# A change to a kernel

A Trainium2 kernel in raw Bass. Each change is traced through the code before it is run; then its result is given, and at the end why.

## The inputs

From the reference program:

~~~python
kernel_name = 'mk_cond_resid_d2_seqx_r4_e79b26'
~~~

The reference program's inputs, by name, type and shape:

~~~text
x: float32 [2, 1024, 256]
cond_1024: float32 [2, 256]
L0_cond_W_in: float32 [256, 256]
L0_cond_b_in: float32 [256]
L0_cond_Wih0: float32 [768, 256]
L0_cond_Whh0: float32 [768, 256]
L0_cond_bih0: float32 [768]
L0_cond_bhh0: float32 [768]
L0_cond_Wih1: float32 [768, 256]
L0_cond_Whh1: float32 [768, 256]
L0_cond_bih1: float32 [768]
L0_cond_bhh1: float32 [768]
L0_cond_W_out: float32 [256, 256]
L0_cond_b_out: float32 [256]
L0_cond_W_gate: float32 [256, 256]
L0_cond_b_gate: float32 [256]
L1_cond_router_W: float32 [512, 8]
L1_cond_router_bias: float32 [8]
L1_cond_w1: float32 [256, 512]
L1_cond_w3: float32 [256, 512]
L1_cond_w2: float32 [512, 256]
L1_cond_W1e: float32 [8, 256, 256]
L1_cond_W2e: float32 [8, 256, 256]
~~~

## The kernel

This version passes the check below. Parts that the changes do not touch are left out, as marked.

~~~python
from contextlib import ExitStack
import concourse.bass as bass
from concourse import mybir
from concourse.alu_op_type import AluOpType as ALU
ACT = mybir.ActivationFunctionType
AX = mybir.AxisListType
F32 = mybir.dt.float32
P = 128
B, T, D = 2, 1024, 256
KT = D // P
NQ = 4
U = D // NQ
UB = U // 32
NGATE = 4
CH = 16
ROWS = CH * B
GROUPS = 6 * [8 * CH] + [7 * CH, 5 * CH, 4 * CH]
LAG = CH + 3
SHORT = 56 * CH
ELT = 4
ROW = 2 + UB * ELT
STEP = B * ROW
HS, E, HE = 512, 8, 256
TB = 512
TG = max(GROUPS) * B
SH = HS // P
UNITS = [("s", i) for i in range(SH)] + [("e", i) for i in range(E)]
def places_biases(t):
    return CH <= t < T - CH
def r_first(l, t):
    s = t + LAG * l
    return s % CH not in ((0, 4, 8, 12) if s >= SHORT else (4, 12))
def projection_pieces(l):
    return {4: 0, 12: 1} if l == 0 else {0: 0, 1: 1}
def mixing_pieces():
    free = [s for s in range(1, GROUPS[0]) if s % CH > 2]
    pieces = [(i, q, kt) for i in range(KT, KT * B * T // TB) for q in range(2) for kt in range(KT)]
    return dict(zip(free, pieces))
class Mixture:
    def __init__(self, first, steps, window):
        self.first, self.end, self.steps, self.window = first, first + steps, steps, window
        self.begin = self.end + LAG + 5
        self.sparse = window >= GROUPS[0]
        self.pieces = range(2 if steps > 5 * CH else 1)
        self.y_done = f"y{KT - 1}{self.pieces[-1]}"
        self.ops = {k: [] for k in ("pe", "act", "dve")}
        self.when, self.value, self.engine = {}, {}, {}
    def add(self, engine, name, waits, issue, beside=False, even=False):
        last = self.ops[engine][-1][0] if self.ops[engine] else -1
        gap = lambda w: 2 if engine == "pe" and self.engine[w] != "pe" else 0 if engine != "pe" and self.engine[w] == "pe" else 1
        h = max([self.when[w] + gap(w) for w in waits] + [last + (0 if beside else 1)])
        while self.busy(engine, h) or even and self.sparse and h % 2:
            h += 1
# ... lines 54 to 57 left out
    def busy(self, engine, h):
        j, part = (h // 2 + self.begin) % CH, h % 2
        if engine == "pe":
            return j in projection_pieces(part ^ 1) or part == 1 and (self.sparse or self.window > 5 * CH and j % 8 != 6)
        if engine == "act":
            return ((j - LAG) if part else j) % CH == 2 or self.sparse and part == 1
        return (j, part) in ((13, 0), (1, 1), (2, 1)) or self.sparse and (j, part) == (14, 0)
    def half(self, name):
        return self.when[name] // self.window
    def total(self, engine, half):
        return sum(1 for n, e in self.engine.items() if e == engine and self.half(n) == half)
    def past_half(self, engine, half):
        mine = [o for o in self.ops[engine] if o[0] // self.window == half]
        late = [k for k, o in enumerate(mine) if any(self.half(w) != half for w in o[2])]
        if late or half == 0:
            k = max(late, default=0)
            return half, k + 1, mine[k][0]
        before = [o for o in self.ops[engine] if o[0] // self.window == half - 1]
        return half - 1, len(before), before[-1][0]
    def past_slot(self, half):
        return max(max(self.past_half(k, half)[2] for k in self.ops), half * self.window) // 2
def gru_moe_kernel(nc, a, out):
    with ExitStack() as ctx:
        def sb(name, *shape):
            return ctx.enter_context(nc.sbuf_tensor(name, list(shape), F32))
        def sem(name):
            return ctx.enter_context(nc.semaphore(name))
        w_in = sb("w_in", P, KT, D)
        w_x = [sb(f"w_x{l}", P, KT, NQ, 3 * U) for l in range(2)]
        w_h = [sb(f"w_h{l}", P, KT, NQ, 3 * U) for l in range(2)]
        biases = [sb(f"biases{l}", P, NGATE * U) for l in range(2)]
        w_out = sb("w_out", P, KT, D)
        w_gate = sb("w_gate", P, KT, D)
        w_r = sb("w_r", P, 2 * KT, 32)
# ... lines 92 to 95 left out
        w_2e = sb("w_2e", P, E, KT, D)
        b_in = sb("b_in", P, KT)
        b_out = sb("b_out", P, KT)
        b_gate = sb("b_gate", P, KT)
        b_r = sb("b_r", P, 1)
        cond = sb("cond", P, KT, B)
        ones = sb("ones", P, ROWS)
        x_t = sb("x_t", P, KT, T * B)
        mixed = sb("mixed", P, KT, T * B + ROWS)
        hist = sb("hist", P, KT, ROWS + T * B)
        w_b = [hist[:, 0, l * NQ * NGATE * U:(l + 1) * NQ * NGATE * U].rearrange("p (q u) -> p q u", q=NQ) for l in range(2)]
        in_bias = sb("in_bias", P, KT, B)
        gate_th = sb("gate_th", P, KT, B)
        gate1 = sb("gate1", P, KT, B)
        b_gate_half = sb("b_gate_half", P, KT)
        r_bias = sb("r_bias", P, B)
        stage = [sb(f"stage{l}", P, KT, ROWS) for l in range(2)]
        cells = [sb(f"cells{l}", P, CH * STEP) for l in range(2)]
        factors = [sb(f"factors{l}", P, STEP) for l in range(2)]
# ... lines 115 to 119 left out
        NB = TG // 32
# ... lines 121 to 139 left out
        banks = [ctx.enter_context(nc.psum_tensor(f"bank{i}", [P, 512], F32)) for i in range(8)]
        r_sums = [[banks[l][:, p * U:(p + 1) * U] for p in range(2)] for l in range(2)]
        sums = [[banks[2 + l][:, p * NGATE * U:(p + 1) * NGATE * U] for p in range(2)] for l in range(2)]
        acc = banks[4][:, :].rearrange("p (m n) -> p m n", m=KT)
        ups = [banks[5 + i][:, :].rearrange("p (m n) -> p m n", n=TG) for i in range(2)]
        SCAN = 2 * 3 * ROWS * UB
        n_scan = [banks[7][:, SCAN + 3 * B * UB * l:SCAN + 3 * B * UB * (l + 1)] for l in range(2)]
        n_first = [banks[7][:, 3 * ROWS * UB * l:3 * ROWS * UB * (l + 1)].rearrange("p (r b e) -> p r b e", b=UB, e=3) for l in range(2)]
        s_ld = sem("s_ld")
        s_xld = [sem(f"s_xld{i}") for i in range(B * T // TB)]
        s_bld = sem("s_bld")
        s_wld = [sem(f"s_wld{l}") for l in range(2)]
        s_mld = sem("s_mld")
        s_set = sem("s_set")
        s_pad = sem("s_pad")
        s_rld = sem("s_rld")
        s_bias = sem("s_bias")
        s_zero = sem("s_zero")
        s_mps = sem("s_mps")
        s_cps = sem("s_cps")
        s_mix = sem("s_mix")
        s_gate = sem("s_gate")
        s_stg = sem("s_stg")
        s_bps = sem("s_bps")
        s_bsb = sem("s_bsb")
        s_x0 = sem("s_x0")
        s_hist = sem("s_hist")
        KINDS = ("r", "pe", "turn", "for_n", "n", "for_h", "h", "pool", "bias", "x", "xn", "go")
        sets = [[{k: sem(f"s_{k}{l}_{p}") for k in KINDS} for p in range(2)] for l in range(2)]
        m_sets = [{k: sem(f"m_{k}_{p}") for k in ("pe", "dve", "act", "out", "go")} for p in range(2)]
        def numbers(semaphores):
            nums = [s.num for s in semaphores.values()]
            assert nums == list(range(nums[0], nums[0] + len(nums)))
            return range(nums[0], nums[0] + len(nums))
        first_loads = [(w_in, "w_in"), (b_in, "b_in"), (cond, "cond"), (w_gate, "w_gate"), (b_gate, "b_gate")]
        gru_loads = [[(w_x[l], f"w_x{l}"), (w_h[l], f"w_h{l}")] for l in range(2)]
        late_loads = [(w_out, "w_out"), (w_1, "w_1"), (w_3, "w_3"), (w_2, "w_2"), (w_1e, "w_1e"), (w_2e, "w_2e"),
                      (b_out, "b_out")]
        NTB = B * T // TB
        def load_x(sp, nb):
            sp.dma_start(x_t[:, :, nb * TB:(nb + 1) * TB], a["x_t"][:, :, nb * TB:(nb + 1) * TB]).then_inc(s_xld[nb], 16)
        def own_rows(j):
            return slice(B * j, B * j + B)
        def cell_part(ap, e):
            return ap.rearrange("p (r x) -> p r x", x=ROW)[:, :, 2 + e::ELT]
        def step_rows(l, j):
            return cells[l][:, j * STEP:(j + 1) * STEP]
        def step_cells(l, j, first=2):
            return cells[l][:, j * STEP + first:(j + 1) * STEP - 2 + first]
        def held(l):
            return cell_part(cells[l][:], 1).rearrange("p r k -> p k r")
        def state_tile(l, j, kt):
            return held(l)[:, kt, 0:B * (j + 1)]
        def schedule(s0, n):
            for s in range(s0, s0 + n):
                yield s, (s if s < T else None), (s - LAG if 0 <= s - LAG < T else None)
        def by_columns(pe, ps, w, x, start, stop):
            for g in range(NQ):
                strip = slice(32 * g, 32 * g + 32)
                mm = pe.matmul(ps[strip], w[:, strip], x, start=start, stop=stop, tile_position=(0, 32 * g),
                               skip_group_check=True)
            return mm
        def by_quarters(pe, ps, w, x, start, stop):
            for g in range(NQ):
                mm = pe.matmul(ps[32 * g:32 * g + 32], w, x, start=start, stop=stop, tile_position=(0, 32 * g),
                               skip_group_check=True)
            return mm
        def feature_tile(w, m):
            return w[:, m * P:(m + 1) * P]
        def mix_input(pe, i, q, kt):
            nb, m = divmod(i, KT)
            if q == kt == 0:
                if m == 0:
                    pe.wait_ge(s_xld[nb], 16)
                if i >= 3:
                    pe.wait_ge(s_mix, B * (i - 2))
            at = TB // 2 * q
            mm = by_columns(pe, banks[4 + i % 3][:, at:at + TB // 2], feature_tile(w_in[:, kt], m),
                            x_t[:, kt, nb * TB + at:nb * TB + at + TB // 2], q == kt == 0, kt == KT - 1)
            if q == 1 and kt == KT - 1:
                mm.then_inc(s_mps, 1)
        def place_biases(pe, l):
            for p in range(2):
                for g in range(NQ):
                    strip = slice(32 * g, 32 * g + 32)
                    pe.matmul(sums[l][p][strip], ones[:, :], w_b[l][:, g, :], start=p == 0, stop=False,
                              tile_position=(0, 32 * g), skip_group_check=True)
                    mm = pe.matmul(r_sums[l][p][strip], ones[:, :], w_b[l][:, g, 2 * U:3 * U], start=p == 0, stop=False,
                                   tile_position=(0, 32 * g), skip_group_check=True)
            mm.then_inc(s_bps, 1)
        def project_all(pe, l, p, kt):
            for g in range(NQ):
                mm = pe.matmul(sums[l][p][32 * g:32 * g + 32, U:], stage[l][:, kt, :], w_x[l][:, kt, g, :],
                               start=False, stop=False, tile_position=(0, 32 * g), skip_group_check=True)
            return mm
        def recur(pe, l, t):
            p, j = t // CH % 2, t % CH
            s = sets[l][p]
            if j:
                pe.wait_ge(s["h"], j)
            elif t >= CH:
                pe.wait_ge(sets[l][1 - p]["h"], CH)
            if j == 0:
                pe.wait_ge(sets[l][1 - p]["xn"], 1)
            if j == CH - 1 and (l == 0 or t < T - 1):
                pe.wait_ge(s["go"], 1)
            if r_first(l, t):
                for kt in range(KT):
                    for g in range(NQ):
                        mm = pe.matmul(r_sums[l][p][32 * g:32 * g + B * (j + 1)], state_tile(l, j, kt), w_h[l][:, kt, g, 2 * U:],
                                       start=False, stop=False, tile_position=(0, 32 * g), skip_group_check=True)
                mm.then_inc(s["r"], 1)
            if j == 3 and places_biases(t):
                pe.wait_ge(s["bias"], 1)
            width = 2 * U if r_first(l, t) else 3 * U
            for kt in range(KT):
                for g in range(NQ):
                    mm = pe.matmul(sums[l][p][32 * g:32 * g + B * (j + 1), 0:width], state_tile(l, j, kt), w_h[l][:, kt, g, 0:width],
                                   start=False, stop=False, tile_position=(0, 32 * g), skip_group_check=True)
            mm.then_inc(s["pe"], 1)
        def project_at(pe, l, s, staged):
            kt = projection_pieces(l)[s % CH]
            p = s // CH % 2
            t = s if l == 0 else s - 1 - LAG
            if kt == 0:
                pe.wait_ge(sets[0][p]["pool"], staged)
                if l == 1 and s // CH == 1:
                    pe.wait_ge(s_wld[1], 16 * len(gru_loads[1]))
                if t >= CH:
                    pe.wait_ge(sets[l][p]["bias"], 1)
            if t >= 0:
                pe.wait_ge(sets[l][p]["turn"], 2 * (t % CH) + 2)
            mm = project_all(pe, l, 1 - p, kt)
            if kt == KT - 1:
                mm.then_inc(sets[l][p]["x"], 1)
        def pe_slots(pe, s0, n, base):
            for s, t0, t1 in schedule(s0, n):
                j = s % CH
                if t0 is not None:
                    recur(pe, 0, t0)
                if s in MIXING:
                    mix_input(pe, *MIXING[s])
                if j in projection_pieces(1) and CH <= s < T + CH:
                    project_at(pe, 1, s, 1)
                mixture_at(pe, "pe", s, 0, base)
                if t1 is not None:
                    recur(pe, 1, t1)
                if j in projection_pieces(0) and s < T - CH:
                    project_at(pe, 0, s, 2)
                mixture_at(pe, "pe", s, 1, base)
        def blocks(ap):
            return ap.rearrange("p (b i) -> p b i", i=32)
        def take_r(v, l, p):
            v.tensor_copy(r_sums[l][p], sums[l][p][:, 2 * U:3 * U])
        def take_n(v, l, p):
            v.transpose(n_second[l][p][:, :, :, 2].rearrange("p i b -> p b i"),
                        blocks(sums[l][p][:, 3 * U:])).then_inc(sets[l][1 - p]["xn"], 1)
        def dve_turn_r(v, l, t):
            p, j = t // CH % 2, t % CH
# ... lines 299 to 305 left out
            if j == CH - 1 and t < T - 1:
                v.wait_ge(s["go"], 1)
            v.transpose(r_pre[l][:].rearrange("p i b -> p b i"), blocks(at)).then_inc(s["turn"], 1)
        def dve_turn_nz(v, l, t):
            p, j = t // CH % 2, t % CH
            s = sets[l][p]
            v.wait_ge(s["pe"], j + 1)
            if j == 0:
                v.wait_ge(sets[l][1 - p]["xn"], 1)
            v.transpose(n_first[l][:, :, :, 2].rearrange("p i b -> p b i"), blocks(sums[l][p][:, 0:U])).then_inc(s["for_n"], 1)
            v.transpose(z_pre[l][:].rearrange("p i b -> p b i"), blocks(sums[l][p][:, U:2 * U])).then_inc(s["turn"], 1)
        def dve_n(v, l, t):
            p, j = t // CH % 2, t % CH
            s = sets[l][p]
            own = own_rows(j)
            v.wait_ge(s["for_n"], 2 * (j + 1))
            v.tensor_tensor_scan(n_scan[l], n_first[l][:, own].rearrange("p i b e -> p (i b e)"),
                                 n_second[l][p][:, own].rearrange("p i b e -> p (i b e)"), 0.0, ALU.mult, ALU.add)\
                .then_inc(s["n"], 1)
        def dve_h(v, l, t):
            p, j = t // CH % 2, t % CH
            s = sets[l][p]
            v.wait_ge(s["for_h"], 2 * (j + 1))
            if j == CH // 2:
                v.wait_ge(s["pool"], 1)
            v.tensor_tensor_scan(step_cells(l, (j + 1) % CH, 0), factors[l][:, 2:], step_cells(l, j), 0.0, ALU.mult, ALU.add)\
                .then_inc(s["h"], 1)
        def dve_slots(v, s0, n, base):
            for s, t0, t1 in schedule(s0, n):
# ... lines 335 to 348 left out
                    if j == 14 and t0 < T - CH:
                        take_n(v, 0, 1 - p)
                mixture_at(v, "dve", s, 0, base)
                if t0 is not None:
                    dve_h(v, 0, t0)
                if t1 is not None:
                    dve_turn_r(v, 1, t1)
                    dve_turn_nz(v, 1, t1)
                if t1 is not None:
                    dve_n(v, 1, t1)
                if CH <= s < T + CH and j == 1:
# ... lines 360 to 364 left out
        def act_r(act, l, t):
            p, j = t // CH % 2, t % CH
            s = sets[l][p]
            own = own_rows(j)
            act.wait_ge(s["turn"], 2 * j + 1)
            if j == CH - 1 and t < T - 1:
                act.wait_ge(s["go"], 1)
            act.activation(n_second[l][p][:, own, :, 0], r_pre[l][:, own], ACT.Tanh, scale=0.5).then_inc(s["for_n"], 1)
        def act_zn(act, l, t):
            p, j = t // CH % 2, t % CH
            s = sets[l][p]
            act.wait_ge(s["turn"], 2 * j + 2)
            act.activation(cell_part(factors[l][:], 2), z_pre[l][:, own_rows(j)], ACT.Tanh, scale=0.5)
            act.wait_ge(s["n"], j + 1)
            n = n_scan[l].rearrange("p (i b e) -> p i b e", i=B, e=3)[:, :, :, 2:]
            to = step_rows(l, j).rearrange("p (i x) -> p i x", x=ROW)[:, :, 2:].rearrange("p i (b e) -> p i b e", e=ELT)[:, :, :, 0::2]
            act.activation(to, n.to_broadcast([P, B, UB, 2]), ACT.Tanh).then_inc(s["for_h"], 1)
            if j == 2 and places_biases(t):
                act.activation(sums[l][1 - p], biases[l][:], ACT.Identity).then_inc(s["bias"], 1)
        def mixed_tanh(act, i, b):
            nb, m = divmod(i, KT)
            if b == 0:
                act.wait_ge(s_mps, i + 1)
            act.activation(mixed[:, m, nb * TB + b:(nb + 1) * TB:B], banks[4 + i % 3][:, b::B], ACT.Tanh,
                           bias=in_bias[:, m, b:b + 1]).then_inc(s_mix, 1)
        def act_slots(act, s0, n, base):
            for s, t0, t1 in schedule(s0, n):
                done = MIXING[s - 1][0] if s - 1 in MIXING and MIXING[s - 1][1:] == (1, KT - 1) else None
                if t0 is not None:
                    act_r(act, 0, t0)
                if t0 is not None:
                    act_zn(act, 0, t0)
                if done is not None:
                    mixed_tanh(act, done, 0)
                mixture_at(act, "act", s, 0, base)
                if t1 is not None:
                    act_r(act, 1, t1)
                    act_zn(act, 1, t1)
                if done is not None:
                    mixed_tanh(act, done, 1)
                mixture_at(act, "act", s, 1, base)
        def pool_await(pool, l, t):
            p, j = t // CH % 2, t % CH
            if j:
                pool.wait_ge(sets[l][p]["h"], j)
            elif t:
                pool.wait_ge(sets[l][1 - p]["go"], 1)
                pool.wait_ge(sets[l][1 - p]["h"], CH)
        def pool_half(pool, l, t):
            p, j = t // CH % 2, t % CH
            pool.tensor_scalar(cell_part(step_rows(l, j), 3), cell_part(step_rows(l, j), 1), 0.5, None, ALU.mult)\
                .then_inc(sets[l][p]["for_h"], 1)
        HALF = ROWS // 2
        def copy_first(pool, to, l):
            pool.tensor_copy(to[:, :, 0:HALF], held(l)[:, :, B:HALF + B])
        def copy_second(pool, to, l, done):
            pool.tensor_copy(to[:, :, HALF:ROWS - B], held(l)[:, :, HALF + B:])
            pool.tensor_copy(to[:, :, ROWS - B:], held(l)[:, :, 0:B]).then_inc(done, 1)
        def gate_history(pool, mix, piece, done):
            kt, b = divmod(piece, B)
            rows = hist[:, kt, ROWS + mix.first * B + b:ROWS + mix.end * B:B]
            gated = pool.tensor_scalar(rows, rows, gate1[:, kt, b:b + 1], None, ALU.mult)
            if piece == KT * B - 1:
                gated.then_inc(done, 1)
        def pool_slots(pool, s0, n, base):
            for s, t0, t1 in schedule(s0, n):
# ... lines 431 to 435 left out
                if t0 is not None:
# ... lines 437 to 439 left out
                    if j == CH // 2:
                        copy_first(pool, stage[1][:], 0)
                    if j == 0:
                        if c % (TB // ROWS) == TB // ROWS - 1 and c < T // CH - 1:
                            pool.wait_ge(s_mix, B * KT * ((c + 1) * ROWS // TB + 1))
                        pool.tensor_copy(stage[0][:], mixed[:, :, bass.ds(base + (c + 1) * ROWS, ROWS)])\
                            .then_inc(sets[0][p]["pool"], 1)
                if t1 is not None:
# ... lines 448 to 452 left out
                    if t1 % CH == 0:
                        now = sets[1][t1 // CH % 2]["pool"]
                        copy_second(pool, hist[:, :, t1 * B:t1 * B + ROWS], 1, now)
                    for mix in mixtures:
                        if 0 <= t1 - mix.end < KT * B:
                            done = sets[1][mix.end // CH % 2]["pool"]
                            if t1 == mix.end:
                                pool.wait_ge(done, 1)
                            gate_history(pool, mix, t1 - mix.end, done)
                if s == T + LAG:
                    pool.wait_ge(sets[1][1]["h"], CH)
                    copy_second(pool, hist[:, :, T * B:T * B + ROWS], 1, s_hist)
                    pool.wait_ge(s_hist, 1)
                    for piece in range(KT * B):
                        gate_history(pool, mixtures[-1], piece, s_hist)
        def sp_slots(sp, s0, n, base):
            for s, t0, t1 in schedule(s0, n):
                for l, t in ((0, t0), (1, t1)):
                    if t is not None and t % CH == 0:
                        p = t // CH % 2
                        now = sets[l][p]
                        sp.wait_ge(now["pe"], 1)
                        sp.wait_ge(now["turn"], 1)
                        sp.wait_ge(now["for_n"], 2)
                        sp.wait_ge(now["for_h"], 2)
                        sp.wait_ge(now["pool"], 2 - l)
                        sp.sem_clear(numbers(sets[l][1 - p]))
                        sp.sem_inc(now["go"], 1)
# ... lines 481 to 484 left out
                for half in range(2):
                    if m != mix.past_slot(half):
                        continue
                    for k in mix.ops:
                        in_set, count, _ = mix.past_half(k, half)
                        sp.wait_ge(m_sets[in_set][k], count)
                    sp.sem_clear(numbers(m_sets[1 - half]))
                    sp.sem_inc(m_sets[half]["go"], 1)
                if m == mix.when[mix.y_done] // 2:
                    wait_for(sp, mix, mix.y_done)
                    sp.dma_start(out[:, :, mix.first * B:mix.end * B], y[:, :, 0:n]).then_inc(m_sets[1]["out"], 16)
                    sp.wait_ge(m_sets[1]["out"], 16)
        mixtures = [Mixture(sum(GROUPS[:g]), n, (GROUPS + GROUPS[-1:])[g + 1]) for g, n in enumerate(GROUPS)]
        def in_window(s):
            for mix in mixtures:
                if mix.begin <= s < mix.begin + mix.window:
                    return mix
        def before(mix):
            return mixtures[mixtures.index(mix) - 1]
        def wait_for(eng, mix, name):
            eng.wait_ge(m_sets[mix.half(name)][mix.engine[name]], mix.value[name])
        def mixture_at(eng, engine, s, part, base):
            mix = in_window(s)
            if mix is None:
                return
            h = (s - mix.begin) * 2 + part
            for at, name, waits, issue in mix.ops[engine]:
                if at != h:
                    continue
                for w in waits:
                    wait_for(eng, mix, w)
                half = h // mix.window
                if name == "out00" and mix is mixtures[0]:
                    eng.wait_ge(s_mld, 16 * (len(late_loads) + NQ))
                    eng.wait_ge(s_mix, B * NTB * KT)
                if name == "out00" and mix is not mixtures[0]:
                    eng.wait_ge(m_sets[1]["dve"], before(mix).value[before(mix).y_done])
                if name == "out00":
                    eng.wait_ge(sets[1][mix.end // CH % 2]["pool"] if mix is not mixtures[-1] else s_hist, 2)
                if mix.value[name] == mix.total(engine, half) and not (mix is mixtures[-1] and half == 1):
                    eng.wait_ge(m_sets[half]["go"], 1)
                issue(eng, mix.first * B).then_inc(m_sets[half][engine], 1)
        def product(ps, w, x, start, stop):
            return lambda pe, col: by_columns(pe, ps, w, x, start, stop)
        TILES = dict(x2=x2, y=y, mid=mid, score_th=score_th, scores=scores, c_all=c_all)
        BLOCKS = dict(by_tok=by_tok, top=top, rest=rest, equal=equal, lead=lead, mask=mask, sel=sel, denom=denom, big=big,
                      recip=recip, tie=tie, comb=comb)
        def views(n):
            cut = {k: t[..., 0:n] for k, t in TILES.items()}
            cut.update((k, t[:, :, 0:n // 32] if k == "by_tok" else t[:, 0:n // 32]) for k, t in BLOCKS.items())
            cut.update(acc=acc[:, :, 0:n], ups=[t[:, :, 0:n] for t in ups], act_t=[t[:, :, 0:n] for t in act_t], hid=[t[:, :, 0:n] for t in hid])
            return cut
        def plan(mix, x2, y, mid, score_th, scores, c_all, by_tok, top, rest, equal, lead, mask, sel, denom, big, recip,
                 tie, comb, acc, ups, act_t, hid):
            TG = mix.steps * B
            TH, NB = TG // len(mix.pieces), TG // 32
            LAST = mix.pieces[-1]
            def tokens(q):
                return slice(TH * q, TH * q + TH)
# ... lines 544 to 587 left out
            def acted(u, m):
                if mix is not mixtures[-1]:
                    return act_t[u % 2][:, m]
                return mixed[:, m, TG * (u - SH):TG * (u - SH + 1)]
            def last_hid(u):
                return f"hid{u}_{LAST}" if UNITS[u][0] == "s" else f"hid{u}_{KT - 1}{LAST}"
# ... lines 594 to 620 left out
            def leader(k, after, values, chosen):
                return [
                    (f"top{k}", after, lambda v, col: v.tensor_reduce(top[:], values, AX.X, ALU.max)),
                    (f"equal{k}", f"top{k}", lambda v, col: v.tensor_tensor(equal[:], values, each(top), ALU.is_equal)),
                    (f"place{k}", f"equal{k}", lambda v, col: v.tensor_tensor(equal[:], equal[:], in_order, ALU.mult)),
                    (f"lead{k}", f"place{k}", lambda v, col: v.tensor_reduce(lead[:], equal[:], AX.X, ALU.max)),
                    (f"chosen{k}", f"lead{k}", lambda v, col: v.tensor_tensor(chosen[:], equal[:], each(lead), ALU.is_equal)),
                ]
            ROUTE = [
                ("s", "score1", lambda v, col: v.tensor_scalar(scores[:, 0], score_th[:], 0.5, 0.5, ALU.mult, ALU.add)),
                ("s_bias", "s", lambda v, col: v.tensor_scalar(scores[:, 1], scores[:, 0], b_r[:, 0:1], None, ALU.add)),
# ... lines 632 to 643 left out
                ("scale", "recip", lambda v, col: v.tensor_tensor(recip[:], recip[:], big[:], ALU.mult)),
# ... lines 645 to 648 left out
            def route(n):
                for name, after, issue in ROUTE[:n]:
                    mix.add("dve", name, (after,), issue)
                del ROUTE[:n]
# ... lines 653 to 686 left out
        for mix in mixtures:
            plan(mix, **views(mix.steps * B))
        MIXING = mixing_pieces()
        END = mixtures[-1].begin + mixtures[-1].window
        def run(eng, slots_of):
            slots_of(eng, 0, END, 0)
        block = ctx.enter_context(nc.Block())
        NSET = 6
        @block.sync
        def _(sp):
            for t, name in first_loads:
                sp.dma_start(t[:], a[name]).then_inc(s_ld, 16)
            sp.wait_ge(s_pad, 2)
            sp.dma_start(w_r[:, :, 0:E], a["w_r"]).then_inc(s_rld, 16)
            load_x(sp, 0)
            for t, name in gru_loads[0]:
                sp.dma_start(t[:], a[name]).then_inc(s_wld[0], 16)
            sp.wait_ge(s_set, 2)
            for l in range(2):
                sp.dma_start(w_b[l][0:1, :, U:NGATE * U], a[f"b_x{l}"]).then_inc(s_bld, 16)
                sp.dma_start(w_b[l][1:2, :, 0:3 * U], a[f"b_h{l}"]).then_inc(s_bld, 16)
            for nb in range(1, NTB):
                load_x(sp, nb)
            for t, name in gru_loads[1]:
                sp.dma_start(t[:], a[name]).then_inc(s_wld[1], 16)
            for t, name in late_loads:
                sp.dma_start(t[:], a[name]).then_inc(s_mld, 16)
            for g in range(NQ):
                sp.dma_start(b_r[32 * g:32 * g + E], a["b_r"]).then_inc(s_mld, 16)
            run(sp, sp_slots)
        @block.tensor
        def _(pe):
            pe.wait_ge(s_ld, 16 * len(first_loads))
            for m in range(KT):
                for kt in range(KT):
                    pe.matmul(banks[0][:, B * m:B * m + B], feature_tile(w_gate[:, kt], m), cond[:, kt, :],
                              start=(kt == 0), stop=(kt == KT - 1))
            pe.wait_ge(s_rld, 16)
            for kt in range(KT):
                mm = by_quarters(pe, banks[1][:, 0:B], w_r[:, KT + kt], cond[:, kt, :], kt == 0, kt == KT - 1)
            mm.then_inc(s_cps, 1)
            for i in range(KT):
                for q in range(2):
                    for kt in range(KT):
                        mix_input(pe, i, q, kt)
            pe.wait_ge(s_bld, 16 * 4)
            pe.wait_ge(s_gate, KT + 1)
            for l in range(2):
                place_biases(pe, l)
            pe.wait_ge(s_bsb, 1)
            pe.wait_ge(s_wld[0], 16 * len(gru_loads[0]))
            pe.wait_ge(s_stg, 1)
            for kt in range(KT):
                mm = project_all(pe, 0, 0, kt)
            mm.then_inc(s_x0, 1)
            run(pe, pe_slots)
        @block.vector
        def _(v):
            v.memset(w_r[:], 0.0).then_inc(s_pad, 1)
            v.memset(b_r[:], 0.0).then_inc(s_pad, 1)
            for l in range(2):
                v.memset(w_b[l][:], 0.0).then_inc(s_set, 1)
            v.memset(ones[:], 1.0).then_inc(s_set, 1)
            for l in range(2):
                v.memset(n_first[l][:, :, :, 0], 0.0)
                v.memset(n_first[l][:, :, :, 1], 0.5)
                for p in range(2):
                    v.memset(n_second[l][p][:, :, :, 1], 0.5)
                v.memset(factors[l][:].rearrange("p (r x) -> p r x", x=ROW)[:, :, 0:2], 0.0)
                v.memset(cell_part(factors[l][:], 0), 0.0)
                v.memset(cell_part(factors[l][:], 1), -1.0)
                last = v.memset(cell_part(factors[l][:], 3), 0.5)
            last.then_inc(s_set, 1)
            v.wait_ge(s_ld, 16 * len(first_loads))
            v.tensor_scalar(b_gate_half[:], b_gate[:], 0.5, None, ALU.mult)
            for b in range(B):
                last = v.tensor_tensor(in_bias[:, :, b], b_in[:], cond[:, :, b], ALU.add)
            last.then_inc(s_bias, 1)
            v.memset(cells[0][:], 0.0).then_inc(s_set, 1)
            for e in range(E):
                v.memset(order[:, e:e + 1], float(E - e))
            v.memset(mixed[:, :, T * B:], 0.0).then_inc(s_set, 1)
            v.wait_ge(s_gate, KT + 1)
            v.tensor_scalar(gate1[:], gate_th[:], 0.5, 1.5, ALU.mult, ALU.add).then_inc(s_bias, 1)
            for l in range(2):
                v.wait_ge(s_bps, l + 1)
                v.tensor_copy(biases[l][:], sums[l][0]).then_inc(s_bsb, 1)
            v.wait_ge(s_x0, 1)
            take_r(v, 0, 0)
            take_n(v, 0, 0)
            run(v, dve_slots)
        @block.scalar
        def _(act):
            act.wait_ge(s_bias, 1)
            act.wait_ge(s_cps, 1)
            for m in range(KT):
                act.activation(gate_th[:, m, :], banks[0][:, B * m:B * m + B], ACT.Tanh, bias=b_gate_half[:, m:m + 1], scale=0.5)\
                   .then_inc(s_gate, 1)
            act.activation(r_bias[:], banks[1][:, 0:B], ACT.Identity, scale=0.5).then_inc(s_gate, 1)
            for i in range(KT):
                for b in range(B):
                    mixed_tanh(act, i, b)
            act.wait_ge(s_gate, KT + 1)
            run(act, act_slots)
        @block.gpsimd
        def _(pool):
            pool.memset(cells[1][:], 0.0).then_inc(s_zero, 1)
            pool.wait_ge(s_zero, 1)
            pool.wait_ge(s_set, NSET)
            pool.wait_ge(s_mix, B * KT)
            pool.tensor_copy(stage[0][:], mixed[:, :, 0:ROWS]).then_inc(s_stg, 1)
            pool.wait_ge(s_bias, 2)
            pool.wait_ge(s_x0, 1)
            run(pool, pool_slots)
def _gate_columns(w, order):
    import numpy as np
    g = w.reshape((3, NQ, U) + w.shape[1:])
    g = np.stack([g[i] for i in order], axis=1)
    return np.moveaxis(g.reshape((NQ, 3 * U) + w.shape[1:]), (0, 1), (-2, -1))
def _state_rows(w):
    return w.reshape((NQ, UB, 32) + w.shape[1:]).swapaxes(1, 2).reshape((P, KT) + w.shape[1:])
def _rows(w):
    return w.reshape((-1, P) + w.shape[1:]).swapaxes(0, 1)
def kernel(**inputs):
# ... lines 811 to 814 left out
    R, Z, N = 0, 1, 2
    tok = lambda v: v.transpose(2, 1, 0).reshape(D, T * B)
    arrays = {
        "x_t": _rows(tok(i["x"])), "cond": _rows(i["cond_1024"].T),
        "w_in": _rows(i["L0_cond_W_in"].T), "b_in": _rows(i["L0_cond_b_in"]),
        "w_out": _state_rows(i["L0_cond_W_out"].T), "b_out": _rows(i["L0_cond_b_out"]),
        "w_gate": _rows(_state_rows(i["L0_cond_W_gate"]).swapaxes(0, 1).reshape(D, D).T),
        "b_gate": _state_rows(i["L0_cond_b_gate"]),
# ... lines 823 to 827 left out
    for l in range(2):
        rows = _state_rows if l else _rows
        arrays[f"w_x{l}"] = rows(_gate_columns(i[f"L0_cond_Wih{l}"], (Z, R, N)))
        arrays[f"w_h{l}"] = _state_rows(_gate_columns(i[f"L0_cond_Whh{l}"], (N, Z, R)))
        arrays[f"b_x{l}"] = _gate_columns(i[f"L0_cond_bih{l}"], (Z, R, N))[None]
        arrays[f"b_h{l}"] = _gate_columns(i[f"L0_cond_bhh{l}"], (N, Z, R))[None]
    arrays = {k: np.ascontiguousarray(v) for k, v in arrays.items()}
    nc = bacc.Bacc("TRN2", target_bir_lowering=False, num_devices=1)
    a = {k: nc.dram_tensor(f"in_{k}", v.shape, F32, kind="ExternalInput").ap() for k, v in arrays.items()}
    out = nc.dram_tensor("out_y", (P, KT, T * B), F32, kind="ExternalOutput").ap()
# ... lines 838 to 842 left out
~~~

## The check

Each version is built for the chip and then run in the instruction-level simulator with its race detector on. The run must end, and the outputs must be finite and agree with the reference within bounds. A version can fail by a data race, a semaphore race, a deadlock, NaN or inf, wrong values, a read of memory that it has not written, or a refusal by the build. The simulator fills memory that was never written with NaN and refuses most reads of bytes that still belong to an earlier tile.

## Change 1, to the kernel above

~~~diff
--- before.py
+++ after.py
@@ -22,6 +22,7 @@
 STEP = B * ROW
 HS, E, HE = 512, 8, 256
 TB = 512
+XB = 2 * ROWS
 TG = max(GROUPS) * B
 SH = HS // P
 UNITS = [("s", i) for i in range(SH)] + [("e", i) for i in range(E)]
@@ -33,8 +34,8 @@
 def projection_pieces(l):
     return {4: 0, 12: 1} if l == 0 else {0: 0, 1: 1}
 def mixing_pieces():
-    free = [s for s in range(1, GROUPS[0]) if s % CH > 2]
-    pieces = [(i, q, kt) for i in range(KT, KT * B * T // TB) for q in range(2) for kt in range(KT)]
+    free = [s for s in range(4, GROUPS[0]) if s % CH > 2]
+    pieces = [(i, q, kt) for i in range(KT * B * T // TB) for q in range(2) for kt in range(KT)]
     return dict(zip(free, pieces))
 class Mixture:
     def __init__(self, first, steps, window):
@@ -100,10 +101,11 @@
         b_r = sb("b_r", P, 1)
         cond = sb("cond", P, KT, B)
         ones = sb("ones", P, ROWS)
+        warm = sb("warm", P, 1)
         x_t = sb("x_t", P, KT, T * B)
         mixed = sb("mixed", P, KT, T * B + ROWS)
         hist = sb("hist", P, KT, ROWS + T * B)
-        w_b = [hist[:, 0, l * NQ * NGATE * U:(l + 1) * NQ * NGATE * U].rearrange("p (q u) -> p q u", q=NQ) for l in range(2)]
+        w_b = [hist[0:2, 0, l * NQ * NGATE * U:(l + 1) * NQ * NGATE * U].rearrange("p (q u) -> p q u", q=NQ) for l in range(2)]
         in_bias = sb("in_bias", P, KT, B)
         gate_th = sb("gate_th", P, KT, B)
         gate1 = sb("gate1", P, KT, B)
@@ -146,13 +148,14 @@
         n_scan = [banks[7][:, SCAN + 3 * B * UB * l:SCAN + 3 * B * UB * (l + 1)] for l in range(2)]
         n_first = [banks[7][:, 3 * ROWS * UB * l:3 * ROWS * UB * (l + 1)].rearrange("p (r b e) -> p r b e", b=UB, e=3) for l in range(2)]
         s_ld = sem("s_ld")
+        s_in = sem("s_in")
+        s_gld = sem("s_gld")
         s_xld = [sem(f"s_xld{i}") for i in range(B * T // TB)]
         s_bld = sem("s_bld")
         s_wld = [sem(f"s_wld{l}") for l in range(2)]
         s_mld = sem("s_mld")
         s_set = sem("s_set")
         s_pad = sem("s_pad")
-        s_rld = sem("s_rld")
         s_bias = sem("s_bias")
         s_zero = sem("s_zero")
         s_mps = sem("s_mps")
@@ -171,13 +174,15 @@
             nums = [s.num for s in semaphores.values()]
             assert nums == list(range(nums[0], nums[0] + len(nums)))
             return range(nums[0], nums[0] + len(nums))
-        first_loads = [(w_in, "w_in"), (b_in, "b_in"), (cond, "cond"), (w_gate, "w_gate"), (b_gate, "b_gate")]
+        first_loads = [(b_in, "b_in"), (cond, "cond")]
+        gate_loads = [(w_gate, "w_gate"), (b_gate, "b_gate")]
         gru_loads = [[(w_x[l], f"w_x{l}"), (w_h[l], f"w_h{l}")] for l in range(2)]
         late_loads = [(w_out, "w_out"), (w_1, "w_1"), (w_3, "w_3"), (w_2, "w_2"), (w_1e, "w_1e"), (w_2e, "w_2e"),
                       (b_out, "b_out")]
         NTB = B * T // TB
         def load_x(sp, nb):
-            sp.dma_start(x_t[:, :, nb * TB:(nb + 1) * TB], a["x_t"][:, :, nb * TB:(nb + 1) * TB]).then_inc(s_xld[nb], 16)
+            at = slice(nb * TB + (XB if nb == 0 else 0), (nb + 1) * TB)
+            sp.dma_start(x_t[:, :, at], a["x_t"][:, :, at]).then_inc(s_xld[nb], 16)
         def own_rows(j):
             return slice(B * j, B * j + B)
         def cell_part(ap, e):
@@ -206,27 +211,61 @@
             return mm
         def feature_tile(w, m):
             return w[:, m * P:(m + 1) * P]
+        def mix_first(pe):
+            for m in range(KT):
+                for kt in range(KT):
+                    mm = by_columns(pe, banks[4 + m][:, 0:XB], feature_tile(w_in[:, kt], m), x_t[:, kt, 0:XB], kt == 0, kt == KT - 1)
+                mm.then_inc(s_mps, 1)
         def mix_input(pe, i, q, kt):
             nb, m = divmod(i, KT)
             if q == kt == 0:
                 if m == 0:
                     pe.wait_ge(s_xld[nb], 16)
-                if i >= 3:
-                    pe.wait_ge(s_mix, B * (i - 2))
-            at = TB // 2 * q
-            mm = by_columns(pe, banks[4 + i % 3][:, at:at + TB // 2], feature_tile(w_in[:, kt], m),
-                            x_t[:, kt, nb * TB + at:nb * TB + at + TB // 2], q == kt == 0, kt == KT - 1)
+                if i == 2:
+                    pe.wait_ge(s_gate, KT + 1)
+                else:
+                    pe.wait_ge(s_mix, B * KT + max(0, B * (i - 2)))
+            first = XB if nb == 0 else 0
+            n = (TB - first) // 2
+            at = first + n * q
+            mm = by_columns(pe, banks[4 + i % 3][:, at:at + n], feature_tile(w_in[:, kt], m),
+                            x_t[:, kt, nb * TB + at:nb * TB + at + n], q == kt == 0, kt == KT - 1)
             if q == 1 and kt == KT - 1:
                 mm.then_inc(s_mps, 1)
         def place_biases(pe, l):
             for p in range(2):
                 for g in range(NQ):
                     strip = slice(32 * g, 32 * g + 32)
-                    pe.matmul(sums[l][p][strip], ones[:, :], w_b[l][:, g, :], start=p == 0, stop=False,
+                    pe.matmul(sums[l][p][strip], ones[0:2, :], w_b[l][:, g, :], start=p == 0, stop=False,
                               tile_position=(0, 32 * g), skip_group_check=True)
-                    mm = pe.matmul(r_sums[l][p][strip], ones[:, :], w_b[l][:, g, 2 * U:3 * U], start=p == 0, stop=False,
+                    mm = pe.matmul(r_sums[l][p][strip], ones[0:2, :], w_b[l][:, g, 2 * U:3 * U], start=p == 0, stop=False,
                                    tile_position=(0, 32 * g), skip_group_check=True)
             mm.then_inc(s_bps, 1)
+        def keep_biases(v, l):
+            v.wait_ge(s_bps, l + 1)
+            v.tensor_copy(biases[l][:], sums[l][0]).then_inc(s_bsb, 1)
+        def gate_products(pe):
+            pe.wait_ge(s_gld, 16 * (len(gate_loads) + 1))
+            for m in range(KT):
+                for kt in range(KT):
+                    pe.matmul(banks[6][:, B * m:B * m + B], feature_tile(w_gate[:, kt], m), cond[:, kt, :],
+                              start=(m == kt == 0), stop=(kt == KT - 1), skip_group_check=True)
+            for kt in range(KT):
+                mm = by_quarters(pe, banks[6][:, B * KT:B * KT + B], w_r[:, KT + kt], cond[:, kt, :], False, kt == KT - 1)
+            mm.then_inc(s_cps, 1)
+        def half_gate_bias(v):
+            v.wait_ge(s_gld, 16 * (len(gate_loads) + 1))
+            v.tensor_scalar(b_gate_half[:], b_gate[:], 0.5, None, ALU.mult).then_inc(s_bias, 1)
+        def gate_tanh(act):
+            act.wait_ge(s_bias, 2)
+            act.wait_ge(s_cps, 1)
+            for m in range(KT):
+                act.activation(gate_th[:, m, :], banks[6][:, B * m:B * m + B], ACT.Tanh, bias=b_gate_half[:, m:m + 1], scale=0.5)\
+                   .then_inc(s_gate, 1)
+            act.activation(r_bias[:], banks[6][:, B * KT:B * KT + B], ACT.Identity, scale=0.5).then_inc(s_gate, 1)
+        def whole_gate(v):
+            v.wait_ge(s_gate, KT + 1)
+            v.tensor_scalar(gate1[:], gate_th[:], 0.5, 1.5, ALU.mult, ALU.add).then_inc(s_bias, 1)
         def project_all(pe, l, p, kt):
             for g in range(NQ):
                 mm = pe.matmul(sums[l][p][32 * g:32 * g + 32, U:], stage[l][:, kt, :], w_x[l][:, kt, g, :],
@@ -265,6 +304,7 @@
                 pe.wait_ge(sets[0][p]["pool"], staged)
                 if l == 1 and s // CH == 1:
                     pe.wait_ge(s_wld[1], 16 * len(gru_loads[1]))
+                    pe.wait_ge(s_bsb, 2)
                 if t >= CH:
                     pe.wait_ge(sets[l][p]["bias"], 1)
             if t >= 0:
@@ -277,8 +317,13 @@
                 j = s % CH
                 if t0 is not None:
                     recur(pe, 0, t0)
+                if s == 1:
+                    pe.wait_ge(s_bld, 16 * 2)
+                    place_biases(pe, 1)
                 if s in MIXING:
                     mix_input(pe, *MIXING[s])
+                if s == 5:
+                    gate_products(pe)
                 if j in projection_pieces(1) and CH <= s < T + CH:
                     project_at(pe, 1, s, 1)
                 mixture_at(pe, "pe", s, 0, base)
@@ -349,6 +394,12 @@
                     if j == 14 and t0 < T - CH:
                         take_n(v, 0, 1 - p)
                 mixture_at(v, "dve", s, 0, base)
+                if s == 2:
+                    keep_biases(v, 1)
+                if s == 4:
+                    half_gate_bias(v)
+                if s == 7:
+                    whole_gate(v)
                 if t0 is not None:
                     dve_h(v, 0, t0)
                 if t1 is not None:
@@ -381,11 +432,16 @@
             act.activation(to, n.to_broadcast([P, B, UB, 2]), ACT.Tanh).then_inc(s["for_h"], 1)
             if j == 2 and places_biases(t):
                 act.activation(sums[l][1 - p], biases[l][:], ACT.Identity).then_inc(s["bias"], 1)
+        def first_tanh(act, m, b):
+            if b == 0:
+                act.wait_ge(s_mps, m + 1)
+            act.activation(mixed[:, m, b:XB:B], banks[4 + m][:, b:XB:B], ACT.Tanh, bias=in_bias[:, m, b:b + 1]).then_inc(s_mix, 1)
         def mixed_tanh(act, i, b):
             nb, m = divmod(i, KT)
+            first = XB if nb == 0 else 0
             if b == 0:
-                act.wait_ge(s_mps, i + 1)
-            act.activation(mixed[:, m, nb * TB + b:(nb + 1) * TB:B], banks[4 + i % 3][:, b::B], ACT.Tanh,
+                act.wait_ge(s_mps, KT + i + 1)
+            act.activation(mixed[:, m, nb * TB + first + b:(nb + 1) * TB:B], banks[4 + i % 3][:, first + b::B], ACT.Tanh,
                            bias=in_bias[:, m, b:b + 1]).then_inc(s_mix, 1)
         def act_slots(act, s0, n, base):
             for s, t0, t1 in schedule(s0, n):
@@ -394,6 +450,8 @@
                     act_r(act, 0, t0)
                 if t0 is not None:
                     act_zn(act, 0, t0)
+                if s == 6:
+                    gate_tanh(act)
                 if done is not None:
                     mixed_tanh(act, done, 0)
                 mixture_at(act, "act", s, 0, base)
@@ -440,8 +498,8 @@
                     if j == CH // 2:
                         copy_first(pool, stage[1][:], 0)
                     if j == 0:
-                        if c % (TB // ROWS) == TB // ROWS - 1 and c < T // CH - 1:
-                            pool.wait_ge(s_mix, B * KT * ((c + 1) * ROWS // TB + 1))
+                        if c == XB // ROWS - 1 or c % (TB // ROWS) == TB // ROWS - 1 and c < T // CH - 1:
+                            pool.wait_ge(s_mix, B * KT * ((c + 1) * ROWS // TB + 2))
                         pool.tensor_copy(stage[0][:], mixed[:, :, bass.ds(base + (c + 1) * ROWS, ROWS)])\
                             .then_inc(sets[0][p]["pool"], 1)
                 if t1 is not None:
@@ -457,6 +515,8 @@
                         if 0 <= t1 - mix.end < KT * B:
                             done = sets[1][mix.end // CH % 2]["pool"]
                             if t1 == mix.end:
+                                if mix is mixtures[0]:
+                                    pool.wait_ge(s_bias, 3)
                                 pool.wait_ge(done, 1)
                             gate_history(pool, mix, t1 - mix.end, done)
                 if s == T + LAG:
@@ -516,7 +576,7 @@
                 half = h // mix.window
                 if name == "out00" and mix is mixtures[0]:
                     eng.wait_ge(s_mld, 16 * (len(late_loads) + NQ))
-                    eng.wait_ge(s_mix, B * NTB * KT)
+                    eng.wait_ge(s_mix, B * (NTB + 1) * KT)
                 if name == "out00" and mix is not mixtures[0]:
                     eng.wait_ge(m_sets[1]["dve"], before(mix).value[before(mix).y_done])
                 if name == "out00":
@@ -691,24 +751,25 @@
         def run(eng, slots_of):
             slots_of(eng, 0, END, 0)
         block = ctx.enter_context(nc.Block())
-        NSET = 6
+        NSET = 4
         @block.sync
         def _(sp):
+            sp.dma_start(x_t[:, :, 0:XB], a["x_t"][:, :, 0:XB]).then_inc(s_in, 16)
+            sp.dma_start(w_in[:], a["w_in"]).then_inc(s_in, 16)
             for t, name in first_loads:
                 sp.dma_start(t[:], a[name]).then_inc(s_ld, 16)
+            for l in range(2):
+                sp.dma_start(w_b[l], a[f"b{l}"]).then_inc(s_bld, 16)
+            sp.wait_ge(s_wld[0], 16 * len(gru_loads[0]))
+            load_x(sp, 0)
+            for t, name in gate_loads:
+                sp.dma_start(t[:], a[name]).then_inc(s_gld, 16)
             sp.wait_ge(s_pad, 2)
-            sp.dma_start(w_r[:, :, 0:E], a["w_r"]).then_inc(s_rld, 16)
-            load_x(sp, 0)
-            for t, name in gru_loads[0]:
-                sp.dma_start(t[:], a[name]).then_inc(s_wld[0], 16)
-            sp.wait_ge(s_set, 2)
-            for l in range(2):
-                sp.dma_start(w_b[l][0:1, :, U:NGATE * U], a[f"b_x{l}"]).then_inc(s_bld, 16)
-                sp.dma_start(w_b[l][1:2, :, 0:3 * U], a[f"b_h{l}"]).then_inc(s_bld, 16)
+            sp.dma_start(w_r[:, :, 0:E], a["w_r"]).then_inc(s_gld, 16)
+            for t, name in gru_loads[1]:
+                sp.dma_start(t[:], a[name]).then_inc(s_wld[1], 16)
             for nb in range(1, NTB):
                 load_x(sp, nb)
-            for t, name in gru_loads[1]:
-                sp.dma_start(t[:], a[name]).then_inc(s_wld[1], 16)
             for t, name in late_loads:
                 sp.dma_start(t[:], a[name]).then_inc(s_mld, 16)
             for g in range(NQ):
@@ -716,23 +777,11 @@
             run(sp, sp_slots)
         @block.tensor
         def _(pe):
-            pe.wait_ge(s_ld, 16 * len(first_loads))
-            for m in range(KT):
-                for kt in range(KT):
-                    pe.matmul(banks[0][:, B * m:B * m + B], feature_tile(w_gate[:, kt], m), cond[:, kt, :],
-                              start=(kt == 0), stop=(kt == KT - 1))
-            pe.wait_ge(s_rld, 16)
-            for kt in range(KT):
-                mm = by_quarters(pe, banks[1][:, 0:B], w_r[:, KT + kt], cond[:, kt, :], kt == 0, kt == KT - 1)
-            mm.then_inc(s_cps, 1)
-            for i in range(KT):
-                for q in range(2):
-                    for kt in range(KT):
-                        mix_input(pe, i, q, kt)
-            pe.wait_ge(s_bld, 16 * 4)
-            pe.wait_ge(s_gate, KT + 1)
-            for l in range(2):
-                place_biases(pe, l)
+            pe.wait_ge(s_set, NSET)
+            pe.wait_ge(s_in, 16 * 2)
+            mix_first(pe)
+            pe.wait_ge(s_bld, 16)
+            place_biases(pe, 0)
             pe.wait_ge(s_bsb, 1)
             pe.wait_ge(s_wld[0], 16 * len(gru_loads[0]))
             pe.wait_ge(s_stg, 1)
@@ -742,10 +791,6 @@
             run(pe, pe_slots)
         @block.vector
         def _(v):
-            v.memset(w_r[:], 0.0).then_inc(s_pad, 1)
-            v.memset(b_r[:], 0.0).then_inc(s_pad, 1)
-            for l in range(2):
-                v.memset(w_b[l][:], 0.0).then_inc(s_set, 1)
             v.memset(ones[:], 1.0).then_inc(s_set, 1)
             for l in range(2):
                 v.memset(n_first[l][:, :, :, 0], 0.0)
@@ -757,36 +802,31 @@
                 v.memset(cell_part(factors[l][:], 1), -1.0)
                 last = v.memset(cell_part(factors[l][:], 3), 0.5)
             last.then_inc(s_set, 1)
+            v.memset(cells[0][:], 0.0).then_inc(s_set, 1)
+            v.memset(mixed[:, :, T * B:], 0.0).then_inc(s_set, 1)
             v.wait_ge(s_ld, 16 * len(first_loads))
-            v.tensor_scalar(b_gate_half[:], b_gate[:], 0.5, None, ALU.mult)
             for b in range(B):
                 last = v.tensor_tensor(in_bias[:, :, b], b_in[:], cond[:, :, b], ALU.add)
             last.then_inc(s_bias, 1)
-            v.memset(cells[0][:], 0.0).then_inc(s_set, 1)
+            v.memset(w_r[:], 0.0).then_inc(s_pad, 1)
+            v.memset(b_r[:], 0.0).then_inc(s_pad, 1)
             for e in range(E):
                 v.memset(order[:, e:e + 1], float(E - e))
-            v.memset(mixed[:, :, T * B:], 0.0).then_inc(s_set, 1)
-            v.wait_ge(s_gate, KT + 1)
-            v.tensor_scalar(gate1[:], gate_th[:], 0.5, 1.5, ALU.mult, ALU.add).then_inc(s_bias, 1)
-            for l in range(2):
-                v.wait_ge(s_bps, l + 1)
-                v.tensor_copy(biases[l][:], sums[l][0]).then_inc(s_bsb, 1)
+            keep_biases(v, 0)
             v.wait_ge(s_x0, 1)
             take_r(v, 0, 0)
             take_n(v, 0, 0)
             run(v, dve_slots)
         @block.scalar
         def _(act):
+            for t, name in gru_loads[0]:
+                act.dma_start(t[:], a[name]).then_inc(s_wld[0], 16)
+            act.wait_ge(s_set, 1)
+            act.activation(warm[:], ones[:, 0:1], ACT.Tanh)
             act.wait_ge(s_bias, 1)
-            act.wait_ge(s_cps, 1)
             for m in range(KT):
-                act.activation(gate_th[:, m, :], banks[0][:, B * m:B * m + B], ACT.Tanh, bias=b_gate_half[:, m:m + 1], scale=0.5)\
-                   .then_inc(s_gate, 1)
-            act.activation(r_bias[:], banks[1][:, 0:B], ACT.Identity, scale=0.5).then_inc(s_gate, 1)
-            for i in range(KT):
                 for b in range(B):
-                    mixed_tanh(act, i, b)
-            act.wait_ge(s_gate, KT + 1)
+                    first_tanh(act, m, b)
             run(act, act_slots)
         @block.gpsimd
         def _(pool):
@@ -795,7 +835,6 @@
             pool.wait_ge(s_set, NSET)
             pool.wait_ge(s_mix, B * KT)
             pool.tensor_copy(stage[0][:], mixed[:, :, 0:ROWS]).then_inc(s_stg, 1)
-            pool.wait_ge(s_bias, 2)
             pool.wait_ge(s_x0, 1)
             run(pool, pool_slots)
 def _gate_columns(w, order):
@@ -829,8 +868,9 @@
         rows = _state_rows if l else _rows
         arrays[f"w_x{l}"] = rows(_gate_columns(i[f"L0_cond_Wih{l}"], (Z, R, N)))
         arrays[f"w_h{l}"] = _state_rows(_gate_columns(i[f"L0_cond_Whh{l}"], (N, Z, R)))
-        arrays[f"b_x{l}"] = _gate_columns(i[f"L0_cond_bih{l}"], (Z, R, N))[None]
-        arrays[f"b_h{l}"] = _gate_columns(i[f"L0_cond_bhh{l}"], (N, Z, R))[None]
+        b_x = _gate_columns(i[f"L0_cond_bih{l}"], (Z, R, N))
+        b_h = _gate_columns(i[f"L0_cond_bhh{l}"], (N, Z, R))
+        arrays[f"b{l}"] = np.stack([np.pad(b_x, ((0, 0), (U, 0))), np.pad(b_h, ((0, 0), (0, U)))])
     arrays = {k: np.ascontiguousarray(v) for k, v in arrays.items()}
     nc = bacc.Bacc("TRN2", target_bir_lowering=False, num_devices=1)
     a = {k: nc.dram_tensor(f"in_{k}", v.shape, F32, kind="ExternalInput").ap() for k, v in arrays.items()}
~~~

### Trace

1. Hunks in order.
 - `XB = 2 * ROWS` = 64. `mixing_pieces` starts at s = 4 and takes all eight tiles.
 - `warm` is new, and `w_b` is cut to partitions 0:2 of `hist`.
 - Semaphores: `s_in` and `s_gld` added, `s_rld` dropped. Loads split into `first_loads` and `gate_loads`. `load_x(0)` skips the first 64 columns.
 - `mix_first` uses banks 4 and 5. `mix_input` has new waits and column ranges. `place_biases` uses two rows.
 - `keep_biases`, `gate_products` (bank 6), `half_gate_bias`, `gate_tanh` and `whole_gate` are new, placed at s = 1, 2, 4, 5, 6, 7.
 - `project_at` waits on `s_bsb`. `first_tanh` is new and `mixed_tanh` changes its counts. `s_mix` and `s_bias` waits change on pool and in the mixture.
 - `NSET` becomes 4. The preambles of all five engines change. The host packs `b0`, `b1`.

2. Mixing schedule. The free slots are s = 4..15, 19..31, 35 and on. There are 8 tiles of 4 pieces, 32 in all. Tile 0 is at s = 4..7, tile 1 at 8..11, tile 2 at 12..15, tile 3 at 19..22, and tile 7 ends at s = 41. The first mixture begins at 128 + 19 + 5 = 152, so banks 4 to 6 are free of it.

3. `s_mix` counts. `first_tanh` gives 4, and each tile gives 2, so the total is 4 + 16 = 20 = `B * (NTB + 1) * KT`. Pool at c = 1 waits for 2·2·(64//512 + 2) = 8, which is tiles 0 and 1. At c = 15 it waits for 12, tiles 2 and 3. At c = 0 it copies columns 32..63, covered by the preamble's wait for 4. The counts are right.

4. Does bank reuse stay ordered? Tiles 0 and 1 wait for `s_mix` ≥ 4, so every `first_tanh` read of banks 4 and 5 is done. Tile 2 (bank 6) waits for `s_gate` ≥ 3, after `gate_tanh` read bank 6. Tile 3 waits for 6 (tile 0 drained), tile 4 for 8, tile 5 for 10. Closed by `pe.wait_ge(s_mix, B * KT + max(0, B * (i - 2)))`.

5. Accumulation flags. Tile 0 writes columns 64..287 and 288..511, with start only at q = kt = 0. The Trainium skill's PSUM page says that the flag clears the bits of the whole bank on the written quadrants, so q = 1, kt = 0 overwrites and kt = 1 adds. In `gate_products` the single start at m = kt = 0 covers all four quadrants; columns 2:4 and 4:6 then overwrite first and add second. Values are right.

6. Could the gate work hang? PE at s = 5 waits for `s_gld` ≥ 48. SP issues these three loads after `s_wld[0]` (issued by ACT before any wait) and `s_pad` ≥ 2, which DVE reaches after `s_ld`. DVE at s = 4 raises `s_bias` to 2. ACT at s = 6 waits for that and `s_cps`, and DVE at s = 7 waits for `s_gate` ≥ 3. Each wait looks back to an earlier slot. `cond` reaches PE through `s_ld` → `s_bias` → `s_mix` → `s_stg`. No cycle in the printed lines.

7. `s_set`. The four increments are `ones`, the last `factors` memset, `cells[0]` and the `mixed` tail, all from DVE. ACT's wait for 1 is met by `ones`, which it reads into `warm`. PE and pool wait for 4. Closed by `NSET = 4`.

8. Shapes. `b_x` is (4, 192), padded to (4, 256); the stack is (2, 4, 256). `w_b[l]` is 2 partitions by 4 by 256, and two of them take 2048 of the 2080 columns. `ones[0:2, :]` against `w_b[l][:, g, :]` contracts over 2 rows into 32 partitions. The partitions of `hist` no longer zeroed are not read through `w_b`. Pool writes `hist` for layer 1 only after t1 starts at s = 19, long after PE's read at s = 1.

9. Layer 1 biases. PE writes banks 3 and 1 at s = 1, DVE reads bank 3 at s = 2 after `s_bps` ≥ 2, and `project_at` for layer 1 at s = 16 waits for `s_bsb` ≥ 2. Closed by `pe.wait_ge(s_bsb, 2)`. Part of `dve_slots` is left out, but the added calls are printed.

10. DMA semaphores, one by one. `s_in`: two loads, wait 32. `s_ld`: two loads, wait 32. `s_gld`: three, wait 48. `s_wld[0]`: two, wait 32. Each `s_xld` has one load. All of these wait for the full total.

11. `s_bld` differs. SP runs `for l in range(2): sp.dma_start(w_b[l], a[f"b{l}"]).then_inc(s_bld, 16)` with nothing between the two. PE runs `pe.wait_ge(s_bld, 16)` and then `place_biases(pe, 0)`, which reads `w_b[0]`; the wait for 32 comes only at s = 1. Before the change the only wait was for 64 over all four loads, so no partial value was used.

12. Can the load of `w_b[1]` meet that wait for 16? The Trainium skill's DMA page says that DMAs issued from one engine do not complete in order, and that two in flight on one semaphore can pass a wait meant for the first. On the hardware queue an outer dimension of 2 uses at most two engines, so at least 14 of each 16 arrive at once; two such loads can exceed 16 before any data lands. Does another wait rescue it? PE's `s_in` ≥ 32 covers only `x_t` and `w_in`, and no event between the two loads orders the first before the second. The suspicion stands: different increments can meet this wait, and the read of `w_b[0]` is not ordered after its load.

13. Remaining: pool's removed `s_bias` wait guarded `gate1`, now covered by `pool.wait_ge(s_bias, 3)` before the first `gate_history`. `s_bias` is raised by DVE alone, in order, so its partial values are sound.

14. Weighing. The schedule, counts, banks and flags close. The one fault is the partial wait on `s_bld`, met in PE's preamble before anything else could fail. It is a wait that either of two unordered DMA increments can satisfy, so the forecast is a semaphore race. The consequent unordered read of `w_b[0]` is the second possible label. A pass would need the detector to treat loads from one queue as completing in order.

Verdict before the run: it fails with a semaphore race (chance of passing: 14 in 100).

### Result

The version failed with a semaphore race.

~~~text
SemaphoreRace: PE (I-1114) waits for semaphore $107 s_bld >= 16, which can be met by SP (I-56) (incremented it to 16) and also by SP (I-57) (incremented it to 32): on hardware the wait may pass after either.
~~~

## Trying a fix

Steps 11 and 12 found this fault: SP's I-56 and I-57 are the loads of `w_b[0]` and `w_b[1]`, and PE's I-1114 is the preamble wait for 16 on `s_bld` ($107). Each load needs its own semaphore, waited to its full 16.

~~~diff
--- before.py
+++ after.py
@@ -152,5 +152,5 @@
         s_gld = sem("s_gld")
         s_xld = [sem(f"s_xld{i}") for i in range(B * T // TB)]
-        s_bld = sem("s_bld")
+        s_bld = [sem(f"s_bld{l}") for l in range(2)]
         s_wld = [sem(f"s_wld{l}") for l in range(2)]
         s_mld = sem("s_mld")
@@ -319,5 +319,5 @@
                     recur(pe, 0, t0)
                 if s == 1:
-                    pe.wait_ge(s_bld, 16 * 2)
+                    pe.wait_ge(s_bld[1], 16)
                     place_biases(pe, 1)
                 if s in MIXING:
@@ -760,5 +760,5 @@
                 sp.dma_start(t[:], a[name]).then_inc(s_ld, 16)
             for l in range(2):
-                sp.dma_start(w_b[l], a[f"b{l}"]).then_inc(s_bld, 16)
+                sp.dma_start(w_b[l], a[f"b{l}"]).then_inc(s_bld[l], 16)
             sp.wait_ge(s_wld[0], 16 * len(gru_loads[0]))
             load_x(sp, 0)
@@ -781,5 +781,5 @@
             pe.wait_ge(s_in, 16 * 2)
             mix_first(pe)
-            pe.wait_ge(s_bld, 16)
+            pe.wait_ge(s_bld[0], 16)
             place_biases(pe, 0)
             pe.wait_ge(s_bsb, 1)
~~~

`s_bld[0]` and `s_bld[1]` each receive one load's 16, so PE's two waits now order `place_biases` after the load it reads. Layer 1's load can still land late without holding back `place_biases(pe, 0)`. One more semaphore is allocated ahead of `sets`, so the consecutive numbers that `numbers` asserts should remain. The other DMA waits take full totals. A hidden fault in left-out lines, or in the two-row matmuls, is the remaining risk. Chance of passing: 85 in 100.

The patched version passed the check.

The pass confirms that each wait on `s_bld` now has one load as its source. That cures the fault: `place_biases` for either layer starts only after its own load's full 16 (the patched version was not run on a chip). No order beyond that is added, and the early start of layer 0 is kept at the price of one more semaphore. The printed lines show no other place to mend.

## Why change 1 failed

The rule, from the Trainium skill's DMA page: two DMAs in flight on one semaphore can reach a partial count before the first has fully landed. A wait for one of them alone therefore needs that load to have its own semaphore, or the other load's increment to be ordered after the wait or after the first load's increments; a wait for the full total of both may share one, as with `s_in`. Before the change one wait for `16 * 4` counted all four loads. A run on a chip could go wrong: PE could read `w_b[0]` too early and place wrong layer 0 biases. For this kernel that was not run.

The trace in hindsight. Steps 11 and 12 decided it and hold. The count in step 12 agrees with the page's 16 − k for an outer dimension of 2: 14 + 14 = 28 exceeds 16. How the builder shapes that transfer is not printed.

Two details are wrong, and neither bears on the verdict. Step 1 counts s = 1 among the slots of the new functions, but that slot holds `place_biases(pe, 1)`. Step 6 puts all three `s_gld` loads after `s_pad`, but SP issues the two `gate_loads` before `sp.wait_ge(s_pad, 2)` and only the load of `w_r` after it.

The patched version keeps the bank, flag, `s_mix` and gate-work lines of steps 3 to 9, so for this check those doubts are settled. Step 14's second label, the unordered read of `w_b[0]`, is the same fault, and the repair removes it.

To carry over. When a wait takes only part of what several DMAs add to one semaphore, check whether those DMAs can be in flight together; if they can, the partial wait does not show which load has landed.
